# A change to a kernel

A Trainium2 kernel in Tile for eight cores. Each change is traced through the code before it is run; then its result is given, and at the end why.

## The inputs

From the reference program:

~~~python
kernel_name = 'mk_flamingo_gated_d1_seqx_r8_ee8ec2'
~~~

The reference program's inputs, by name, type and shape, before any split over the cores:

~~~text
x: bfloat16 [32, 128, 128]
ctx_1024: bfloat16 [32, 128, 128]
g_xattn: bfloat16 [1]
g_ffn: bfloat16 [1]
L0_xattn_Wqkv: bfloat16 [128, 384]
L0_xattn_bqkv: bfloat16 [384]
L0_xattn_Wqkv_aux: bfloat16 [128, 384]
L0_xattn_bqkv_aux: bfloat16 [384]
L0_xattn_Wo: bfloat16 [128, 128]
L0_xattn_bo: bfloat16 [128]
L0_xattn_g: bfloat16 [16]
L0_ffn_gate_w: bfloat16 [64, 128]
L0_ffn_gate_bias: bfloat16 [64]
L0_ffn_We_gate: bfloat16 [64, 128, 64]
L0_ffn_We_up: bfloat16 [64, 128, 64]
L0_ffn_We_down: bfloat16 [64, 64, 128]
L0_ffn_Ws_gate: bfloat16 [128, 64]
L0_ffn_Ws_up: bfloat16 [128, 64]
L0_ffn_Ws_down: bfloat16 [64, 128]
~~~

## The kernel

This version passes the check below.

~~~python
from contextlib import ExitStack
import concourse.bass as bass
import concourse.tile as tile
from concourse import mybir
from concourse.kernels.custom_comms.operand import get_peer_info
from concourse.libnrt import ArmIdentity
ACT = mybir.ActivationFunctionType
ALU = mybir.AluOpType
AX = mybir.AxisListType
ENG = mybir.EngineType
F32 = mybir.dt.float32
BF = mybir.dt.bfloat16
I32 = mybir.dt.int32
NB = 4
H = 16
DH = 8
D = 128
E = 64
NP = 32
NH = 2
HB = NB // NH
SCALE = 1.0 / (DH ** 0.5)
def input_shard_spec():
    c = ("core_a", "core_b", "hbm")
    return {"x": (c, None, None), "ctx_1024": (c, None, None)}
def _root_of(arm, n):
    want = arm.logical - arm.logical % 8
    base = int(arm) - int(arm) % 8
    for k in range(base, base + 8):
        a = ArmIdentity(k, n=n)
        if a.logical == want:
            return a
    raise AssertionError
def kernel(tc: tile.TileContext, ins: dict, outs: list) -> None:
    nc = tc.nc
    out = outs[0]
    ctx = ExitStack()
    with ctx:
        ctx.enter_context(nc.allow_low_precision(reason="bf16 operands"))
        cst = ctx.enter_context(tc.sbuf_pool(name="cst", bufs=1))
        wrk = ctx.enter_context(tc.sbuf_pool(name="wrk", bufs=2))
        moe = ctx.enter_context(tc.sbuf_pool(name="moe", bufs=6))
        dram = ctx.enter_context(tc.tile_pool(name="dram", bufs=1, space=bass.MemoryType.DRAM))
        pbig = ctx.enter_context(tc.psum_pool(name="pbig", bufs=3))
        pm = ctx.enter_context(tc.psum_pool(name="pm", bufs=2))
        def big(dt=F32, n=512):
            return pbig.tile([128, 2, n], dt, name="big", tag="big")
        def misc(shape, dt=F32):
            return pm.tile(shape, dt, name="misc", tag="m")
        x_sb = cst.tile([128, NH, 2, D], BF, name="x_sb")
        c_sb = cst.tile([128, NH, 2, D], BF, name="c_sb")
        wq = cst.tile([128, 384], BF, name="wq")
        wa = cst.tile([128, 384], BF, name="wa")
        bcol = cst.tile([128, 2, 2], BF, name="bcol")
        bv = cst.tile([128, 2, D], BF, name="bv")
        bo = cst.tile([128, D], BF, name="bo")
        wo = cst.tile([128, D], BF, name="wo")
        gw = cst.tile([64, D], BF, name="gw")
        gb = cst.tile([128, E], BF, name="gb")
        gh = cst.tile([128, H], BF, name="gh")
        gx = cst.tile([128, 2], BF, name="gx")
        wg = cst.tile([128, E + 2, 64], BF, name="wg")
        wu = cst.tile([128, E + 2, 64], BF, name="wu")
        wd = cst.tile([128, NP + 1, D], BF, name="wd")
        def tok(ap):
            return ap.rearrange("b t d -> (b t) d").rearrange("(h p i) d -> p h (i d)", h=NH, i=2)
        def flat(t, h):
            return t[:, h].rearrange("p i d -> p (i d)")
        xin, cin = tok(ins["x"][:, :, :]), tok(ins["ctx_1024"][:, :, :])
        nc.sync.dma_start(out=flat(x_sb, 0), in_=xin[:, 0])
        nc.scalar.dma_start(out=c_sb[:].rearrange("p h i d -> p h (i d)"), in_=cin)
        nc.sync.dma_start(out=wq[:], in_=ins["L0_xattn_Wqkv"][:, :])
        nc.scalar.dma_start(out=wa[:], in_=ins["L0_xattn_Wqkv_aux"][:, :])
        for s, n in enumerate(("L0_xattn_bqkv", "L0_xattn_bqkv_aux")):
            nc.sync.dma_start(out=bcol[:, s, :], in_=ins[n][0:256].rearrange("(c p) -> p c", p=128))
        nc.sync.dma_start(out=gh[:], in_=ins["L0_xattn_g"][None, :].to_broadcast([128, H]))
        nc.sync.dma_start(out=flat(x_sb, 1), in_=xin[:, 1])
        nc.sync.dma_start(out=gx[:, 0:1], in_=ins["g_xattn"][None, :].to_broadcast([128, 1]))
        nc.sync.dma_start(out=gx[:, 1:2], in_=ins["g_ffn"][None, :].to_broadcast([128, 1]))
        for s, n in enumerate(("L0_xattn_bqkv", "L0_xattn_bqkv_aux")):
            nc.sync.dma_start(out=bv[:, s, :], in_=ins[n][256:384][None, :].to_broadcast([128, D]))
        nc.sync.dma_start(out=gw[:], in_=ins["L0_ffn_gate_w"][:, :])
        nc.sync.dma_start(out=bo[:], in_=ins["L0_xattn_bo"][None, :].to_broadcast([128, D]))
        nc.sync.dma_start(out=wo[:], in_=ins["L0_xattn_Wo"][:, :])
        nc.sync.dma_start(out=gb[:], in_=ins["L0_ffn_gate_bias"][None, :].to_broadcast([128, E]))
        nc.sync.dma_start(out=wg[:, E, :], in_=ins["L0_ffn_Ws_gate"][:, :])
        nc.sync.dma_start(out=wu[:, E, :], in_=ins["L0_ffn_Ws_up"][:, :])
        nc.sync.dma_start(out=wd[0:64, NP, :], in_=ins["L0_ffn_Ws_down"][:, :])
        for q in range(4):
            es = slice(q * 16, (q + 1) * 16)
            ps = slice(q * 8, (q + 1) * 8)
            nc.sync.dma_start(out=wg[:, es, :], in_=ins["L0_ffn_We_gate"][es, :, :].rearrange("e h f -> h e f"))
            nc.sync.dma_start(out=wu[:, es, :], in_=ins["L0_ffn_We_up"][es, :, :].rearrange("e h f -> h e f"))
            nc.sync.dma_start(out=wd[:, ps, :],
                              in_=ins["L0_ffn_We_down"][es, :, :].rearrange("(p two) f h -> (two f) p h", two=2))
        identb = cst.tile([128, 128], BF, name="identb")
        identf = cst.tile([128, 128], F32, name="identf")
        nc.vector.memset(identb[:], 0.0)
        mhalf = cst.tile([128, 2], F32, name="mhalf")
        nc.vector.memset(mhalf[:], -0.5)
        nc.gpsimd.affine_select(out=identb[:], in_=identb[:], compare_op=ALU.not_equal, fill=1.0, base=0,
                                pattern=[[-1, 128]], channel_multiplier=1)
        pidx = cst.tile([128, 1], I32, name="pidx")
        nc.gpsimd.iota(pidx[:], pattern=[[0, 1]], base=0, channel_multiplier=1)
        nc.gpsimd.memset(wg[:, E + 1, :], 0.0)
        nc.gpsimd.memset(wu[:, E + 1, :], 0.0)
        nc.gpsimd.memset(wd[64:128, NP, :], 0.0)
        jidx = cst.tile([128, 1], I32, name="jidx")
        jf = cst.tile([128, 1], F32, name="jf")
        jm = cst.tile([128, 4], BF, name="jm")
        warm = cst.tile([128, 1], F32, name="warm")
        nc.scalar.activation(warm[:], mhalf[:, 0:1], ACT.Exp)
        xnT = cst.tile([128, NB, 128], BF, name="xnT")
        cT = cst.tile([128, NB, 128], BF, name="cT")
        qbd = cst.tile([128, NB, 4, 128], BF, name="qbd")
        kT = cst.tile([128, 2, NB, 128], BF, name="kT")
        vau = cst.tile([128, 2, NB, H, DH + 1], BF, name="vau")
        xb = cst.tile([128, NH, 2, D], F32, name="xb")
        x1 = cst.tile([128, NH, 2, D], F32, name="x1")
        xhT = cst.tile([128, NH, 2, 128], BF, name="xhT")
        cwb = cst.tile([128, NH, NP, 256], BF, name="cwb")
        fin = cst.tile([128, NH, 2, D], BF, name="fin")
        every = cst.tile([128, 8, NH, 256], BF, name="every")
        for s in range(2):
            nc.vector.memset(vau[:, s, :, :, DH], 1.0)
        bcf = cst.tile([128, 2, 2], F32, name="bcf")
        gt = cst.tile([128, H], F32, name="gt")
        gate = cst.tile([128, 2, H], F32, name="gate")
        tg = cst.tile([128, 2], F32, name="tg")
        def ln_stats(src):
            st = wrk.tile([128, 2, 6], F32, name="st", tag="st")
            mv = wrk.tile([128, 2, 2], F32, name="mv", tag="mv")
            ve = wrk.tile([128, 2], F32, name="ve", tag="ve")
            rs = wrk.tile([128, 2], F32, name="rs", tag="rs")
            for i in range(2):
                nc.vector.bn_stats(st[:, i, :], src[:, i, :])
            for i in range(2):
                nc.vector.bn_aggr(mv[:, i, :], st[:, i, :])
            nc.vector.tensor_scalar(ve[:], mv[:, :, 1], 1e-5, None, op0=ALU.add)
            nc.gpsimd.tensor_tensor(rs[:], ve[:], mhalf[:], op=ALU.pow)
            return mv, rs
        def ln_apply(src, dst, mv, rs):
            for i in range(2):
                nc.vector.tensor_scalar(dst[:, i, :], src[:, i, :], mv[:, i, 0:1], rs[:, i:i + 1],
                                        op0=ALU.subtract, op1=ALU.mult)
        def t2(ap):
            return ap.rearrange("p (b t) -> p b t", b=HB)
        def evac_t(engine, dst, pt, h):
            o = dst[:, 2 * h:2 * h + 2, :].rearrange("d b (i p) -> d i b p", i=2)
            engine(o, pt[:].rearrange("d i (b p) -> d i b p", b=2))
        def project_v(sidx, src, w, h, pv):
            for b in range(HB):
                nc.tensor.matmul(pv[:, b * 128:(b + 1) * 128], lhsT=src[:, 2 * h + b, :], rhs=w[:, 256:384],
                                 start=True, stop=True)
        def evac_v(sidx, h, pv):
            nc.vector.tensor_tensor(vau[:, sidx, 2 * h:2 * h + 2, :, 0:DH],
                                    pv.rearrange("p (b h d) -> p b h d", b=HB, h=H),
                                    gate[:, sidx, :].unsqueeze(1).unsqueeze(3).to_broadcast([128, HB, H, DH]), op=ALU.mult)
        def ctx_kv(h):
            bs = slice(2 * h, 2 * h + 2)
            pt = misc([128, 2, 128], BF)
            for i in range(2):
                nc.tensor.transpose(pt[:, i, :], c_sb[:, h, i, :], identb[:])
            evac_t(nc.scalar.copy, cT, pt, h)
            ps = big()
            nc.tensor.matmul(ps[:, 0, 0:256], lhsT=wa[:, 128:256], rhs=cT[:, bs, :], start=True, stop=True)
            project_v(1, cT, wa, h, ps[:, 1, 0:256])
            return ps
        def ctx_k(h, ps):
            nc.scalar.activation(kT[:, 1, 2 * h:2 * h + 2, :], t2(ps[:, 0, 0:256]), ACT.Identity, bias=bcf[:, 1, 1:2])
        def x_T(h, xn):
            pt = misc([128, 2, 128], BF)
            for i in range(2):
                nc.tensor.transpose(pt[:, i, :], xn[:, i, :], identb[:])
            evac_t(nc.vector.tensor_copy, xnT, pt, h)
        def x_q(h):
            bs = slice(2 * h, 2 * h + 2)
            ps = big()
            nc.tensor.matmul(ps[:, 0, 0:256], lhsT=wq[:, 0:128], rhs=xnT[:, bs, :], start=True, stop=True)
            nc.tensor.matmul(ps[:, 1, 0:256], lhsT=wq[:, 128:256], rhs=xnT[:, bs, :], start=True, stop=True)
            qT = wrk.tile([128, 2, 128], BF, name="qT", tag="qT")
            nc.vector.tensor_scalar(qT[:], t2(ps[:, 0, 0:256]), bcf[:, 0, 0:1], None, op0=ALU.add)
            for b in range(2):
                nc.vector.tensor_tensor(qbd[:, 2 * h + b], qT[:, b].unsqueeze(1).to_broadcast([128, 4, 128]),
                                        jm[:].unsqueeze(2).to_broadcast([128, 4, 128]), op=ALU.mult)
            return ps
        def x_k(h, ps):
            o, i = kT[:, 0, 2 * h:2 * h + 2, :], t2(ps[:, 1, 0:256])
            if h == 0:
                nc.scalar.activation(o, i, ACT.Identity, bias=bcf[:, 0, 1:2])
            else:
                nc.vector.tensor_scalar(o, i, bcf[:, 0, 1:2], None, op0=ALU.add)
        def x_v(h):
            pv = misc([128, 256])
            project_v(0, xnT, wq, h, pv[:])
            evac_v(0, h, pv[:])
        dsv = cst.tile([128, NB, 2 * H], F32, name="dsv")
        atT = {}
        def attention(b):
            h, k2 = divmod(b, HB)
            if k2 == 0:
                atT[h] = wrk.tile([128, 2, 128], BF, name="atT", tag="atT")
            o = misc([128, 2, H, DH + 1])
            for s in (1, 0):
                for c in range(2):
                    ps = big()
                    for k in range(2):
                        i = c * 2 + k
                        r = slice(32 * i, 32 * i + 32)
                        nc.tensor.matmul(ps[:, k, :], lhsT=kT[r, s, b, :], rhs=qbd[r, b, :, :], start=True, stop=True)
                    e = moe.tile([128, 8, 128], BF, name="e", tag="e")
                    nc.scalar.activation(e[:], ps[:].rearrange("p a n -> p (a n)"), ACT.Exp)
                    for hh in range(8):
                        hd = c * 8 + hh
                        nc.tensor.matmul(o[:, s, hd, :], lhsT=e[:, hh, :], rhs=vau[:, s, b, hd, :], start=True, stop=True)
            combine(b, o)
        def combine(b, o):
            h, k2 = divmod(b, HB)
            of = o[:].rearrange("p s h e -> p (s h) e")
            nc.vector.reciprocal(dsv[:, b, :], of[:, :, DH])
            t = wrk.tile([128, 2, H * DH], F32, name="t", tag="t")
            nc.vector.tensor_tensor(t[:].rearrange("p s (h d) -> p (s h) d", d=DH), of[:, :, 0:DH],
                                    dsv[:, b, :].unsqueeze(2).to_broadcast([128, 2 * H, DH]), op=ALU.mult)
            at = wrk.tile([128, D], BF, name="at", tag="at")
            nc.vector.tensor_tensor(at[:], t[:, 0], t[:, 1], op=ALU.add)
            pt = misc([128, 128], BF)
            nc.tensor.transpose(pt[:], at[:], identb[:])
            nc.vector.tensor_copy(atT[h][:, :, k2 * 64:(k2 + 1) * 64], pt[:].rearrange("c (i p) -> c i p", i=2))
        def outproj(h):
            pw = misc([128, 2, D])
            for i in range(2):
                nc.tensor.matmul(pw[:, i, :], lhsT=atT[h][:, i, :], rhs=wo[:], start=True, stop=True)
            nc.vector.scalar_tensor_tensor(x1[:, h], pw[:], tg[:, 0:1], xb[:, h], op0=ALU.mult, op1=ALU.add)
        def route(h):
            xf = wrk.tile([128, HB, D], F32, name="xf", tag="xf")
            ln_apply(x1[:, h], xf, *ln_stats(x1[:, h]))
            pt = misc([128, HB, 128])
            for i in range(HB):
                nc.tensor.transpose(pt[:, i, :], xf[:, i, :], identf[:])
            xl = wrk.tile([128, HB, 128], BF, name="xl", tag="xl")
            nc.vector.tensor_copy(xhT[:, h], pt[:])
            nc.vector.tensor_tensor(xl[:], pt[:], xhT[:, h], op=ALU.subtract)
            pl = misc([128, HB, E])
            for i in range(HB):
                nc.tensor.matmul(pl[:, i, :], lhsT=xhT[:, h, i, :], rhs=gwT[:], start=True, stop=False)
                nc.tensor.matmul(pl[:, i, :], lhsT=xl[:, i, :], rhs=gwT[:], start=False, stop=True)
            sg = wrk.tile([128, HB, E], F32, name="sg", tag="sg")
            nc.scalar.activation(sg[:], pl[:], ACT.Tanh, scale=0.5)
            nc.vector.tensor_scalar(sg[:], sg[:], 0.5, 0.5, op0=ALU.mult, op1=ALU.add)
            sc = wrk.tile([128, HB, E], F32, name="sc", tag="sc")
            nc.vector.tensor_tensor(sc[:], sg[:], gbf[:].unsqueeze(1).to_broadcast([128, HB, E]), op=ALU.add)
            gs = wrk.tile([128, HB, 8], F32, name="gs", tag="gs")
            g8 = wrk.tile([128, HB, 8, 8], F32, name="g8", tag="g8")
            t8 = wrk.tile([128, HB, 8], F32, name="t8", tag="t8")
            gm = wrk.tile([128, HB, 8], F32, name="gm", tag="gm")
            for i in range(HB):
                for g in range(8):
                    nc.vector.max(g8[:, i, g, :], sc[:, i, g * 8:(g + 1) * 8])
            nc.vector.tensor_tensor(gs[:], g8[:, :, :, 0], g8[:, :, :, 1], op=ALU.add)
            for i in range(HB):
                nc.vector.max(t8[:, i, :], gs[:, i, :])
                nc.vector.tensor_scalar(gm[:, i, :], gs[:, i, :], t8[:, i, 3:4], None, op0=ALU.is_ge)
            nc.vector.tensor_scalar(gm[:], gm[:], 1e30, -1e30, op0=ALU.mult, op1=ALU.add)
            mk = wrk.tile([128, HB, E], F32, name="mk", tag="mk")
            nc.vector.tensor_tensor(mk[:].rearrange("p b (g e) -> p (b g) e", g=8),
                                    sc[:].rearrange("p b (g e) -> p (b g) e", g=8),
                                    gm[:].rearrange("p b g -> p (b g)").unsqueeze(2).to_broadcast([128, HB * 8, 8]), op=ALU.add)
            m8 = wrk.tile([128, HB, 8], F32, name="m8", tag="m8")
            w = wrk.tile([128, HB, E], F32, name="w", tag="w")
            den = wrk.tile([128, HB], F32, name="den", tag="den")
            for i in range(HB):
                nc.vector.max(m8[:, i, :], mk[:, i, :])
                nc.vector.scalar_tensor_tensor(w[:, i, :], mk[:, i, :], m8[:, i, 7:8], sg[:, i, :],
                                               op0=ALU.is_ge, op1=ALU.mult, accum_out=den[:, i:i + 1])
            rd = wrk.tile([128, HB], F32, name="rd", tag="rd")
            nc.vector.tensor_scalar(rd[:], den[:], 1e-20, None, op0=ALU.add)
            nc.vector.reciprocal(rd[:], rd[:])
            wb = wrk.tile([128, HB, E], BF, name="wb", tag="wb")
            for i in range(HB):
                nc.vector.tensor_scalar(wb[:, i, :], w[:, i, :], rd[:, i:i + 1], 2.5, op0=ALU.mult, op1=ALU.mult)
            pt = misc([64, HB, 128], BF)
            for i in range(HB):
                nc.tensor.transpose(pt[:, i, :], wb[:, i, :], identb[:])
            wT = wrk.tile([64, HB * 128], BF, name="wT", tag="wT")
            nc.vector.tensor_copy(wT[:], pt[:].rearrange("e b t -> e (b t)"))
            wdr = dram.tile([E, HB * 128], BF, name=f"wdr{h}")
            nc.sync.dma_start(out=wdr[:], in_=wT[:])
            for q in range(4):
                for two in range(2):
                    src = wdr[:].rearrange("(p two) t -> two p t", two=2)[two, q * 8:(q + 1) * 8, :]
                    nc.sync.dma_start(out=cwb[two * 64:two * 64 + 64, h, q * 8:(q + 1) * 8, :],
                                      in_=src.unsqueeze(0).to_broadcast([64, 8, HB * 128]))
        def experts(h):
            N = 256
            y = misc([128, 2, D])
            groups = [(NP,)] + [(2 * g, 2 * g + 1) for g in range(NP // 2)]
            first = True
            for gi, prs in enumerate(groups):
                pg = big()
                n = len(prs)
                for t, w in ((0, wg), (1, wu)):
                    for k, p in enumerate(prs):
                        nc.tensor.matmul(pg[:, t, k * N:(k + 1) * N], lhsT=w[:, 2 * p:2 * p + 2, :].rearrange("h e f -> h (e f)"),
                                         rhs=xhT[:, h], start=True, stop=True)
                s = moe.tile([128, 2, N], BF, name="s", tag="s")
                nc.scalar.activation(s[:, 0:n, :], pg[:, 0, 0:n * N].rearrange("p (k t) -> p k t", k=n), ACT.Silu)
                u = moe.tile([128, 2, N], BF, name="u", tag="u")
                uin = pg[:, 1, 0:n * N].rearrange("p (k t) -> p k t", k=n)
                if gi % 3 == 2:
                    uc = moe.tile([128, 2, N], BF, name="uc", tag="uc")
                    nc.scalar.copy(uc[:], uin)
                    uin = uc[:]
                nc.vector.tensor_tensor(u[:, 0:n, :], uin, s[:, 0:n, :], op=ALU.mult)
                if n == 2:
                    hm = moe.tile([128, 2, N], BF, name="hm", tag="hm")
                    eng = nc.gpsimd if gi % 3 and gi < len(groups) - 2 else nc.vector
                    eng.tensor_tensor(hm[:], u[:], cwb[:, h, prs[0]:prs[0] + 2, :], op=ALU.mult)
                else:
                    hm = u
                for k, p in enumerate(prs):
                    for i in range(HB):
                        last = gi == len(groups) - 1 and k == n - 1
                        nc.tensor.matmul(y[:, i, :], lhsT=hm[:, k, i * 128:(i + 1) * 128], rhs=wd[:, p, :],
                                         start=first, stop=last, skip_group_check=True)
                        first = False
                yield
            nc.vector.scalar_tensor_tensor(fin[:, h], y[:], tg[:, 1:2], x1[:, h], op0=ALU.mult, op1=ALU.add)
        gwT = cst.tile([128, E], BF, name="gwT")
        gbf = cst.tile([128, E], F32, name="gbf")
        def prepare():
            nc.scalar.activation(tg[:], gx[:], ACT.Tanh)
            nc.gpsimd.tensor_copy(identf[:], identb[:])
            nc.gpsimd.tensor_copy(gbf[:], gb[:])
            ptg = misc([128, E], BF)
            nc.tensor.transpose(ptg[:], gw[:], identb[0:64, 0:64])
            nc.vector.tensor_copy(gwT[:], ptg[:])
            bg = cst.tile([128, 2, D], F32, name="bg")
            for s in range(2):
                nc.gpsimd.tensor_tensor(bg[:, s, :].rearrange("p (h d) -> p h d", d=DH),
                                        bv[:, s, :].rearrange("p (h d) -> p h d", d=DH),
                                        gate[:, s, :].unsqueeze(2).to_broadcast([128, H, DH]), op=ALU.mult)
            bs = cst.tile([128, D], BF, name="bs")
            nc.gpsimd.tensor_tensor(bs[:], bg[:, 0], bg[:, 1], op=ALU.add)
            pt = misc([128, 128], BF)
            nc.tensor.transpose(pt[:], bs[:], identb[:])
            bT = cst.tile([128, 128], BF, name="bT")
            nc.vector.tensor_copy(bT[:], pt[:])
            pc = misc([128, D])
            nc.tensor.matmul(pc[:], lhsT=bT[:], rhs=wo[:], start=True, stop=True)
            crow = cst.tile([128, D], F32, name="crow")
            nc.vector.tensor_tensor(crow[:], pc[:], bo[:], op=ALU.add)
            nc.vector.tensor_scalar(crow[:], crow[:], tg[:, 0:1], None, op0=ALU.mult)
            for h in range(NH):
                nc.gpsimd.tensor_tensor(xb[:, h], x_sb[:, h], crow[:].unsqueeze(1).to_broadcast([128, 2, D]), op=ALU.add)
        n_arm = 128
        with tc.collective(replica_groups=[list(range(8))], shared_outs=[every[:]], sems=NH) as cc:
            def ship(h):
                ov = out[:, :, :].rearrange("(r b) t d -> r (b t) d", r=8)[:, h * 256:(h + 1) * 256, :]
                ov = ov.rearrange("r (p i) d -> p r (i d)", i=2)
                for arm in tc.SwitchCoreId([ENG.Pool, ENG.SP], n=n_arm):
                    root = _root_of(arm, n_arm)
                    rank = arm.logical % 8
                    if rank:
                        pi = get_peer_info(arm.pa, root.pa)
                        cc.remote_dma(every[:, rank, h, :], flat(fin, h), remote_sem=cc.sems[h],
                                      pid=pi.peer_pid, routing_id=pi.peer_routing_id, dma_engine_mask=pi.peer_dma_mask)
                    else:
                        total = 0
                        for k in range(int(arm) - int(arm) % 8, int(arm) - int(arm) % 8 + 8):
                            a = ArmIdentity(k, n=n_arm)
                            if k != int(arm):
                                total += bin(get_peer_info(a.pa, root.pa).peer_dma_mask).count("1")
                        if h == 0:
                            cc.wait_entry_barrier(synchronizes=[every[:]])
                        nc.sync.dma_start(out=ov[:, 0], in_=flat(fin, h))
                        cc.wait_inc(cc.sems[h], total, acquire=[every[:, :, h, :]])
                        nc.sync.dma_start(out=ov[:, 1:8], in_=every[:, 1:8, h, :])
            with tc.manual_schedule(engines={ENG.Activation, ENG.DVE, ENG.Pool}):
                l0 = ln_stats(x_sb[:, 0])
                nc.vector.tensor_scalar(jidx[:], pidx[:], 3, 3, op0=ALU.logical_shift_right, op1=ALU.bitwise_and)
                nc.vector.tensor_copy(jf[:], jidx[:])
                for j in range(4):
                    nc.vector.tensor_scalar(jm[:, j:j + 1], jf[:], float(j), SCALE, op0=ALU.is_equal, op1=ALU.mult)
                c0 = ctx_kv(0)
                xn0 = wrk.tile([128, 2, D], BF, name="xn", tag="xn")
                ln_apply(x_sb[:, 0], xn0, *l0)
                nc.vector.tensor_copy(bcf[:], bcol[:])
                ctx_k(0, c0)
                x_T(0, xn0)
                p0 = x_q(0)
                x_k(0, p0)
                nc.scalar.activation(gt[:], gh[:], ACT.Tanh, scale=0.5)
                for k in range(2):
                    nc.vector.tensor_scalar(gate[:, k, :], gt[:], k - 0.5, 0.5, op0=ALU.mult, op1=ALU.add)
                evac_v(1, 0, c0[:, 1, 0:256])
                x_v(0)
                l1 = ln_stats(x_sb[:, 1])
                xn1 = wrk.tile([128, 2, D], BF, name="xn", tag="xn")
                ln_apply(x_sb[:, 1], xn1, *l1)
                attention(0)
                x_T(1, xn1)
                p1 = x_q(1)
                x_k(1, p1)
                x_v(1)
                c1 = ctx_kv(1)
                ctx_k(1, c1)
                evac_v(1, 1, c1[:, 1, 0:256])
            with tc.manual_schedule(engines={ENG.Activation}):
                attention(1)
                prepare()
                outproj(0)
                attention(2)
                route(0)
                attention(3)
                outproj(1)
                e0 = experts(0)
                for _ in range(4):
                    next(e0)
                route(1)
                for _ in e0:
                    pass
                ship(0)
                for _ in experts(1):
                    pass
                ship(1)
~~~

## The check

Each version is built for the chip and then run in the instruction-level simulator with its race detector on. The run must end, and the outputs must be finite and agree with the reference within bounds. A version can fail by a data race, a semaphore race, a deadlock, NaN or inf, wrong values, a read of memory that it has not written, or a refusal by the build. The simulator fills memory that was never written with NaN and refuses most reads of bytes that still belong to an earlier tile. Tile gives a tile its slot at its first write; tiles of one tag take their slots in the order in which the code first writes them, while other ready work may be reordered; a deadlock over slots is found when the kernel is built.

## Change 1, to the kernel above

~~~diff
--- before.py
+++ after.py
@@ -39,12 +39,14 @@
         ctx.enter_context(nc.allow_low_precision(reason="bf16 operands"))
         cst = ctx.enter_context(tc.sbuf_pool(name="cst", bufs=1))
         wrk = ctx.enter_context(tc.sbuf_pool(name="wrk", bufs=2))
-        moe = ctx.enter_context(tc.sbuf_pool(name="moe", bufs=6))
+        moe = ctx.enter_context(tc.sbuf_pool(name="moe", bufs=3))
+        hmp = ctx.enter_context(tc.sbuf_pool(name="hmp", bufs=8))
         dram = ctx.enter_context(tc.tile_pool(name="dram", bufs=1, space=bass.MemoryType.DRAM))
         pbig = ctx.enter_context(tc.psum_pool(name="pbig", bufs=3))
-        pm = ctx.enter_context(tc.psum_pool(name="pm", bufs=2))
-        def big(dt=F32, n=512):
-            return pbig.tile([128, 2, n], dt, name="big", tag="big")
+        pm = ctx.enter_context(tc.psum_pool(name="pm", bufs=1))
+        po = ctx.enter_context(tc.psum_pool(name="po", bufs=1))
+        def big():
+            return pbig.tile([128, 2, 512], F32, name="big", tag="big")
         def misc(shape, dt=F32):
             return pm.tile(shape, dt, name="misc", tag="m")
         x_sb = cst.tile([128, NH, 2, D], BF, name="x_sb")
@@ -148,84 +150,103 @@
         def evac_t(engine, dst, pt, h):
             o = dst[:, 2 * h:2 * h + 2, :].rearrange("d b (i p) -> d i b p", i=2)
             engine(o, pt[:].rearrange("d i (b p) -> d i b p", b=2))
-        def project_v(sidx, src, w, h, pv):
-            for b in range(HB):
-                nc.tensor.matmul(pv[:, b * 128:(b + 1) * 128], lhsT=src[:, 2 * h + b, :], rhs=w[:, 256:384],
-                                 start=True, stop=True)
-        def evac_v(sidx, h, pv):
-            nc.vector.tensor_tensor(vau[:, sidx, 2 * h:2 * h + 2, :, 0:DH],
-                                    pv.rearrange("p (b h d) -> p b h d", b=HB, h=H),
-                                    gate[:, sidx, :].unsqueeze(1).unsqueeze(3).to_broadcast([128, HB, H, DH]), op=ALU.mult)
-        def ctx_kv(h):
-            bs = slice(2 * h, 2 * h + 2)
-            pt = misc([128, 2, 128], BF)
+        def transpose2(src, ident, dt):
+            pt = misc([128, 2, 128], dt)
             for i in range(2):
-                nc.tensor.transpose(pt[:, i, :], c_sb[:, h, i, :], identb[:])
-            evac_t(nc.scalar.copy, cT, pt, h)
-            ps = big()
-            nc.tensor.matmul(ps[:, 0, 0:256], lhsT=wa[:, 128:256], rhs=cT[:, bs, :], start=True, stop=True)
-            project_v(1, cT, wa, h, ps[:, 1, 0:256])
-            return ps
-        def ctx_k(h, ps):
-            nc.scalar.activation(kT[:, 1, 2 * h:2 * h + 2, :], t2(ps[:, 0, 0:256]), ACT.Identity, bias=bcf[:, 1, 1:2])
-        def x_T(h, xn):
-            pt = misc([128, 2, 128], BF)
-            for i in range(2):
-                nc.tensor.transpose(pt[:, i, :], xn[:, i, :], identb[:])
-            evac_t(nc.vector.tensor_copy, xnT, pt, h)
-        def x_q(h):
+                nc.tensor.transpose(pt[:, i, :], src[:, i, :], ident[:])
+            return pt
+        def project(src, w, h, with_q):
             bs = slice(2 * h, 2 * h + 2)
             ps = big()
-            nc.tensor.matmul(ps[:, 0, 0:256], lhsT=wq[:, 0:128], rhs=xnT[:, bs, :], start=True, stop=True)
-            nc.tensor.matmul(ps[:, 1, 0:256], lhsT=wq[:, 128:256], rhs=xnT[:, bs, :], start=True, stop=True)
+            if with_q:
+                nc.tensor.matmul(ps[:, 0, 0:256], lhsT=w[:, 0:128], rhs=src[:, bs, :], start=True, stop=True)
+            nc.tensor.matmul(ps[:, 0, 256:512], lhsT=w[:, 128:256], rhs=src[:, bs, :], start=True, stop=True)
+            for b in range(HB):
+                nc.tensor.matmul(ps[:, 1, b * 128:(b + 1) * 128], lhsT=src[:, 2 * h + b, :], rhs=w[:, 256:384],
+                                 start=True, stop=True)
+            return ps
+        def evac_v(k, h, ps):
+            nc.vector.tensor_tensor(vau[:, k, 2 * h:2 * h + 2, :, 0:DH],
+                                    ps[:, 1, 0:256].rearrange("p (b h d) -> p b h d", b=HB, h=H),
+                                    gate[:, k, :].unsqueeze(1).unsqueeze(3).to_broadcast([128, HB, H, DH]), op=ALU.mult)
+        def evac_k(k, h, ps, act):
+            o, i = kT[:, k, 2 * h:2 * h + 2, :], t2(ps[:, 0, 256:512])
+            if act:
+                nc.scalar.activation(o, i, ACT.Identity, bias=bcf[:, k, 1:2])
+            else:
+                nc.vector.tensor_scalar(o, i, bcf[:, k, 1:2], None, op0=ALU.add)
+        def evac_q(ps):
             qT = wrk.tile([128, 2, 128], BF, name="qT", tag="qT")
             nc.vector.tensor_scalar(qT[:], t2(ps[:, 0, 0:256]), bcf[:, 0, 0:1], None, op0=ALU.add)
-            for b in range(2):
-                nc.vector.tensor_tensor(qbd[:, 2 * h + b], qT[:, b].unsqueeze(1).to_broadcast([128, 4, 128]),
-                                        jm[:].unsqueeze(2).to_broadcast([128, 4, 128]), op=ALU.mult)
-            return ps
-        def x_k(h, ps):
-            o, i = kT[:, 0, 2 * h:2 * h + 2, :], t2(ps[:, 1, 0:256])
-            if h == 0:
-                nc.scalar.activation(o, i, ACT.Identity, bias=bcf[:, 0, 1:2])
-            else:
-                nc.vector.tensor_scalar(o, i, bcf[:, 0, 1:2], None, op0=ALU.add)
-        def x_v(h):
-            pv = misc([128, 256])
-            project_v(0, xnT, wq, h, pv[:])
-            evac_v(0, h, pv[:])
-        dsv = cst.tile([128, NB, 2 * H], F32, name="dsv")
+            return qT
+        def mask_q(b, qT):
+            nc.vector.tensor_tensor(qbd[:, b], qT[:, b % 2].unsqueeze(1).to_broadcast([128, 4, 128]),
+                                    jm[:].unsqueeze(2).to_broadcast([128, 4, 128]), op=ALU.mult)
+        def project_second():
+            mv, rs = ln_stats(x_sb[:, 1])
+            yield
+            xn = wrk.tile([128, 2, D], BF, name="xn", tag="xn")
+            ln_apply(x_sb[:, 1], xn, mv, rs)
+            yield
+            pt = transpose2(xn, identb, BF)
+            evac_t(nc.vector.tensor_copy, xnT, pt, 1)
+            yield
+            ps = project(xnT, wq, 1, True)
+            qT = evac_q(ps)
+            evac_k(0, 1, ps, False)
+            evac_v(0, 1, ps)
+            yield
+            pt = transpose2(c_sb[:, 1], identb, BF)
+            evac_t(nc.vector.tensor_copy, cT, pt, 1)
+            mask_q(2, qT)
+            yield
+            pc = project(cT, wa, 1, False)
+            evac_k(1, 1, pc, False)
+            evac_v(1, 1, pc)
+            mask_q(3, qT)
+        rcp = cst.tile([128, NB, 2 * H], F32, name="rcp")
         atT = {}
-        def attention(b):
+        units = [(b, k, c) for b in range(NB) for k in (1, 0) for c in range(2)]
+        sps, es, ots = {}, {}, {}
+        def scores(n):
+            if n >= len(units):
+                return
+            b, k, c = units[n]
+            sps[n] = big()
+            for m in range(2):
+                r = slice(32 * (2 * c + m), 32 * (2 * c + m) + 32)
+                nc.tensor.matmul(sps[n][:, m, :], lhsT=kT[r, k, b, :], rhs=qbd[r, b, :, :], start=True, stop=True)
+        def exps(n):
+            es[n] = moe.tile([128, 8, 128], BF, name="e", tag="e")
+            nc.scalar.activation(es[n][:], sps.pop(n)[:].rearrange("p a n -> p (a n)"), ACT.Exp)
+        def values(n):
+            b, k, c = units[n]
+            if b not in ots:
+                ots[b] = po.tile([128, 2, H, DH + 1], F32, name="o", tag="o")
+            e = es.pop(n)
+            for m in range(8):
+                hd = 8 * c + m
+                nc.tensor.matmul(ots[b][:, k, hd, :], lhsT=e[:, m, :], rhs=vau[:, k, b, hd, :], start=True, stop=True)
+        def combine(b):
             h, k2 = divmod(b, HB)
             if k2 == 0:
                 atT[h] = wrk.tile([128, 2, 128], BF, name="atT", tag="atT")
-            o = misc([128, 2, H, DH + 1])
-            for s in (1, 0):
-                for c in range(2):
-                    ps = big()
-                    for k in range(2):
-                        i = c * 2 + k
-                        r = slice(32 * i, 32 * i + 32)
-                        nc.tensor.matmul(ps[:, k, :], lhsT=kT[r, s, b, :], rhs=qbd[r, b, :, :], start=True, stop=True)
-                    e = moe.tile([128, 8, 128], BF, name="e", tag="e")
-                    nc.scalar.activation(e[:], ps[:].rearrange("p a n -> p (a n)"), ACT.Exp)
-                    for hh in range(8):
-                        hd = c * 8 + hh
-                        nc.tensor.matmul(o[:, s, hd, :], lhsT=e[:, hh, :], rhs=vau[:, s, b, hd, :], start=True, stop=True)
-            combine(b, o)
-        def combine(b, o):
-            h, k2 = divmod(b, HB)
-            of = o[:].rearrange("p s h e -> p (s h) e")
-            nc.vector.reciprocal(dsv[:, b, :], of[:, :, DH])
+            of = ots[b][:].rearrange("p s h e -> p (s h) e")
+            nc.vector.reciprocal(rcp[:, b, :], of[:, :, DH])
             t = wrk.tile([128, 2, H * DH], F32, name="t", tag="t")
             nc.vector.tensor_tensor(t[:].rearrange("p s (h d) -> p (s h) d", d=DH), of[:, :, 0:DH],
-                                    dsv[:, b, :].unsqueeze(2).to_broadcast([128, 2 * H, DH]), op=ALU.mult)
+                                    rcp[:, b, :].unsqueeze(2).to_broadcast([128, 2 * H, DH]), op=ALU.mult)
             at = wrk.tile([128, D], BF, name="at", tag="at")
             nc.vector.tensor_tensor(at[:], t[:, 0], t[:, 1], op=ALU.add)
+            yield
             pt = misc([128, 128], BF)
             nc.tensor.transpose(pt[:], at[:], identb[:])
             nc.vector.tensor_copy(atT[h][:, :, k2 * 64:(k2 + 1) * 64], pt[:].rearrange("c (i p) -> c i p", i=2))
+            yield
+            if k2 == HB - 1:
+                outproj(h)
+                yield
+                yield from route(h)
         def outproj(h):
             pw = misc([128, 2, D])
             for i in range(2):
@@ -233,20 +254,26 @@
             nc.vector.scalar_tensor_tensor(x1[:, h], pw[:], tg[:, 0:1], xb[:, h], op0=ALU.mult, op1=ALU.add)
         def route(h):
             xf = wrk.tile([128, HB, D], F32, name="xf", tag="xf")
-            ln_apply(x1[:, h], xf, *ln_stats(x1[:, h]))
+            mv, rs = ln_stats(x1[:, h])
+            yield
+            ln_apply(x1[:, h], xf, mv, rs)
+            yield
             pt = misc([128, HB, 128])
             for i in range(HB):
                 nc.tensor.transpose(pt[:, i, :], xf[:, i, :], identf[:])
             xl = wrk.tile([128, HB, 128], BF, name="xl", tag="xl")
             nc.vector.tensor_copy(xhT[:, h], pt[:])
             nc.vector.tensor_tensor(xl[:], pt[:], xhT[:, h], op=ALU.subtract)
+            yield
             pl = misc([128, HB, E])
             for i in range(HB):
                 nc.tensor.matmul(pl[:, i, :], lhsT=xhT[:, h, i, :], rhs=gwT[:], start=True, stop=False)
                 nc.tensor.matmul(pl[:, i, :], lhsT=xl[:, i, :], rhs=gwT[:], start=False, stop=True)
             sg = wrk.tile([128, HB, E], F32, name="sg", tag="sg")
+            yield
             nc.scalar.activation(sg[:], pl[:], ACT.Tanh, scale=0.5)
             nc.vector.tensor_scalar(sg[:], sg[:], 0.5, 0.5, op0=ALU.mult, op1=ALU.add)
+            yield
             sc = wrk.tile([128, HB, E], F32, name="sc", tag="sc")
             nc.vector.tensor_tensor(sc[:], sg[:], gbf[:].unsqueeze(1).to_broadcast([128, HB, E]), op=ALU.add)
             gs = wrk.tile([128, HB, 8], F32, name="gs", tag="gs")
@@ -254,17 +281,21 @@
             t8 = wrk.tile([128, HB, 8], F32, name="t8", tag="t8")
             gm = wrk.tile([128, HB, 8], F32, name="gm", tag="gm")
             for i in range(HB):
+                yield
                 for g in range(8):
                     nc.vector.max(g8[:, i, g, :], sc[:, i, g * 8:(g + 1) * 8])
+            yield
             nc.vector.tensor_tensor(gs[:], g8[:, :, :, 0], g8[:, :, :, 1], op=ALU.add)
             for i in range(HB):
                 nc.vector.max(t8[:, i, :], gs[:, i, :])
                 nc.vector.tensor_scalar(gm[:, i, :], gs[:, i, :], t8[:, i, 3:4], None, op0=ALU.is_ge)
             nc.vector.tensor_scalar(gm[:], gm[:], 1e30, -1e30, op0=ALU.mult, op1=ALU.add)
+            yield
             mk = wrk.tile([128, HB, E], F32, name="mk", tag="mk")
             nc.vector.tensor_tensor(mk[:].rearrange("p b (g e) -> p (b g) e", g=8),
                                     sc[:].rearrange("p b (g e) -> p (b g) e", g=8),
                                     gm[:].rearrange("p b g -> p (b g)").unsqueeze(2).to_broadcast([128, HB * 8, 8]), op=ALU.add)
+            yield
             m8 = wrk.tile([128, HB, 8], F32, name="m8", tag="m8")
             w = wrk.tile([128, HB, E], F32, name="w", tag="w")
             den = wrk.tile([128, HB], F32, name="den", tag="den")
@@ -272,12 +303,14 @@
                 nc.vector.max(m8[:, i, :], mk[:, i, :])
                 nc.vector.scalar_tensor_tensor(w[:, i, :], mk[:, i, :], m8[:, i, 7:8], sg[:, i, :],
                                                op0=ALU.is_ge, op1=ALU.mult, accum_out=den[:, i:i + 1])
+            yield
             rd = wrk.tile([128, HB], F32, name="rd", tag="rd")
             nc.vector.tensor_scalar(rd[:], den[:], 1e-20, None, op0=ALU.add)
             nc.vector.reciprocal(rd[:], rd[:])
             wb = wrk.tile([128, HB, E], BF, name="wb", tag="wb")
             for i in range(HB):
                 nc.vector.tensor_scalar(wb[:, i, :], w[:, i, :], rd[:, i:i + 1], 2.5, op0=ALU.mult, op1=ALU.mult)
+            yield
             pt = misc([64, HB, 128], BF)
             for i in range(HB):
                 nc.tensor.transpose(pt[:, i, :], wb[:, i, :], identb[:])
@@ -290,45 +323,60 @@
                     src = wdr[:].rearrange("(p two) t -> two p t", two=2)[two, q * 8:(q + 1) * 8, :]
                     nc.sync.dma_start(out=cwb[two * 64:two * 64 + 64, h, q * 8:(q + 1) * 8, :],
                                       in_=src.unsqueeze(0).to_broadcast([64, 8, HB * 128]))
-        def experts(h):
-            N = 256
-            y = misc([128, 2, D])
-            groups = [(NP,)] + [(2 * g, 2 * g + 1) for g in range(NP // 2)]
-            first = True
-            for gi, prs in enumerate(groups):
-                pg = big()
-                n = len(prs)
-                for t, w in ((0, wg), (1, wu)):
-                    for k, p in enumerate(prs):
-                        nc.tensor.matmul(pg[:, t, k * N:(k + 1) * N], lhsT=w[:, 2 * p:2 * p + 2, :].rearrange("h e f -> h (e f)"),
-                                         rhs=xhT[:, h], start=True, stop=True)
-                s = moe.tile([128, 2, N], BF, name="s", tag="s")
-                nc.scalar.activation(s[:, 0:n, :], pg[:, 0, 0:n * N].rearrange("p (k t) -> p k t", k=n), ACT.Silu)
-                u = moe.tile([128, 2, N], BF, name="u", tag="u")
-                uin = pg[:, 1, 0:n * N].rearrange("p (k t) -> p k t", k=n)
-                if gi % 3 == 2:
-                    uc = moe.tile([128, 2, N], BF, name="uc", tag="uc")
-                    nc.scalar.copy(uc[:], uin)
-                    uin = uc[:]
-                nc.vector.tensor_tensor(u[:, 0:n, :], uin, s[:, 0:n, :], op=ALU.mult)
-                if n == 2:
-                    hm = moe.tile([128, 2, N], BF, name="hm", tag="hm")
-                    eng = nc.gpsimd if gi % 3 and gi < len(groups) - 2 else nc.vector
-                    eng.tensor_tensor(hm[:], u[:], cwb[:, h, prs[0]:prs[0] + 2, :], op=ALU.mult)
-                else:
-                    hm = u
-                for k, p in enumerate(prs):
-                    for i in range(HB):
-                        last = gi == len(groups) - 1 and k == n - 1
-                        nc.tensor.matmul(y[:, i, :], lhsT=hm[:, k, i * 128:(i + 1) * 128], rhs=wd[:, p, :],
-                                         start=first, stop=last, skip_group_check=True)
-                        first = False
-                yield
-            nc.vector.scalar_tensor_tensor(fin[:, h], y[:], tg[:, 1:2], x1[:, h], op0=ALU.mult, op1=ALU.add)
+        NG = NP // 2 + 1
+        glist = [(h, g) for h in range(NH) for g in range(NG)]
+        gus, ss, us, hms = {}, {}, {}, {}
+        ybox = []
+        def pairs_of(g):
+            return (NP,) if g == 0 else (2 * g - 2, 2 * g - 1)
+        def gate_up(n):
+            if n >= len(glist):
+                return
+            h, g = glist[n]
+            gus[n] = big()
+            for t, w in ((0, wg), (1, wu)):
+                for k, p in enumerate(pairs_of(g)):
+                    nc.tensor.matmul(gus[n][:, t, k * 256:(k + 1) * 256],
+                                     lhsT=w[:, 2 * p:2 * p + 2, :].rearrange("h e f -> h (e f)"),
+                                     rhs=xhT[:, h], start=True, stop=True)
+        def silu_mul(n, copy):
+            h, g = glist[n]
+            w = 256 * len(pairs_of(g))
+            gu = gus.pop(n)
+            s = moe.tile([128, 512], BF, name="s", tag="s")
+            nc.scalar.activation(s[:, 0:w], gu[:, 0, 0:w], ACT.Silu)
+            uin = gu[:, 1, 0:w]
+            if copy:
+                uc = moe.tile([128, 512], BF, name="uc", tag="uc")
+                nc.scalar.copy(uc[:, 0:w], uin)
+                uin = uc[:, 0:w]
+            us[n] = hmp.tile([128, 512], BF, name="u", tag="u")
+            nc.vector.tensor_tensor(us[n][:, 0:w], uin, s[:, 0:w], op=ALU.mult)
+        def weigh(n, pool):
+            h, g = glist[n]
+            if g == 0:
+                hms[n] = us.pop(n)
+                return
+            hms[n] = hmp.tile([128, 512], BF, name="hm", tag="hm")
+            p = pairs_of(g)[0]
+            eng = nc.gpsimd if pool else nc.vector
+            eng.tensor_tensor(hms[n][:], us.pop(n)[:], cwb[:, h, p:p + 2, :].rearrange("p k t -> p (k t)"), op=ALU.mult)
+        def down(n):
+            h, g = glist[n]
+            if not ybox:
+                ybox.append(po.tile([128, NH, 2, D], F32, name="y", tag="o"))
+            y = ybox[0]
+            hm = hms.pop(n)
+            prs = pairs_of(g)
+            for k, p in enumerate(prs):
+                for i in range(2):
+                    nc.tensor.matmul(y[:, h, i, :], lhsT=hm[:, k * 256 + i * 128:k * 256 + (i + 1) * 128], rhs=wd[:, p, :],
+                                     start=n == 0 and k == 0 and i == 0, stop=g == NG - 1 and k == 1, skip_group_check=True)
+            if g == NG - 1:
+                nc.vector.scalar_tensor_tensor(fin[:, h], y[:, h], tg[:, 1:2], x1[:, h], op0=ALU.mult, op1=ALU.add)
         gwT = cst.tile([128, E], BF, name="gwT")
         gbf = cst.tile([128, E], F32, name="gbf")
         def prepare():
-            nc.scalar.activation(tg[:], gx[:], ACT.Tanh)
             nc.gpsimd.tensor_copy(identf[:], identb[:])
             nc.gpsimd.tensor_copy(gbf[:], gb[:])
             ptg = misc([128, E], BF)
@@ -339,12 +387,16 @@
                 nc.gpsimd.tensor_tensor(bg[:, s, :].rearrange("p (h d) -> p h d", d=DH),
                                         bv[:, s, :].rearrange("p (h d) -> p h d", d=DH),
                                         gate[:, s, :].unsqueeze(2).to_broadcast([128, H, DH]), op=ALU.mult)
+            yield
             bs = cst.tile([128, D], BF, name="bs")
             nc.gpsimd.tensor_tensor(bs[:], bg[:, 0], bg[:, 1], op=ALU.add)
+            yield
+            yield
             pt = misc([128, 128], BF)
             nc.tensor.transpose(pt[:], bs[:], identb[:])
             bT = cst.tile([128, 128], BF, name="bT")
             nc.vector.tensor_copy(bT[:], pt[:])
+            yield
             pc = misc([128, D])
             nc.tensor.matmul(pc[:], lhsT=bT[:], rhs=wo[:], start=True, stop=True)
             crow = cst.tile([128, D], F32, name="crow")
@@ -354,72 +406,88 @@
                 nc.gpsimd.tensor_tensor(xb[:, h], x_sb[:, h], crow[:].unsqueeze(1).to_broadcast([128, 2, D]), op=ALU.add)
         n_arm = 128
         with tc.collective(replica_groups=[list(range(8))], shared_outs=[every[:]], sems=NH) as cc:
-            def ship(h):
-                ov = out[:, :, :].rearrange("(r b) t d -> r (b t) d", r=8)[:, h * 256:(h + 1) * 256, :]
-                ov = ov.rearrange("r (p i) d -> p r (i d)", i=2)
+            def ship():
+                ovs = [out[:, :, :].rearrange("(r b) t d -> r (b t) d", r=8)[:, h * 256:(h + 1) * 256, :]
+                       .rearrange("r (p i) d -> p r (i d)", i=2) for h in range(NH)]
                 for arm in tc.SwitchCoreId([ENG.Pool, ENG.SP], n=n_arm):
                     root = _root_of(arm, n_arm)
                     rank = arm.logical % 8
                     if rank:
                         pi = get_peer_info(arm.pa, root.pa)
-                        cc.remote_dma(every[:, rank, h, :], flat(fin, h), remote_sem=cc.sems[h],
-                                      pid=pi.peer_pid, routing_id=pi.peer_routing_id, dma_engine_mask=pi.peer_dma_mask)
+                        for h in range(NH):
+                            cc.remote_dma(every[:, rank, h, :], flat(fin, h), remote_sem=cc.sems[h],
+                                          pid=pi.peer_pid, routing_id=pi.peer_routing_id, dma_engine_mask=pi.peer_dma_mask)
                     else:
                         total = 0
                         for k in range(int(arm) - int(arm) % 8, int(arm) - int(arm) % 8 + 8):
                             a = ArmIdentity(k, n=n_arm)
                             if k != int(arm):
                                 total += bin(get_peer_info(a.pa, root.pa).peer_dma_mask).count("1")
-                        if h == 0:
-                            cc.wait_entry_barrier(synchronizes=[every[:]])
-                        nc.sync.dma_start(out=ov[:, 0], in_=flat(fin, h))
-                        cc.wait_inc(cc.sems[h], total, acquire=[every[:, :, h, :]])
-                        nc.sync.dma_start(out=ov[:, 1:8], in_=every[:, 1:8, h, :])
-            with tc.manual_schedule(engines={ENG.Activation, ENG.DVE, ENG.Pool}):
+                        cc.wait_entry_barrier(synchronizes=[every[:]])
+                        for h in range(NH):
+                            nc.sync.dma_start(out=ovs[h][:, 0], in_=flat(fin, h))
+                            cc.wait_inc(cc.sems[h], total, acquire=[every[:, :, h, :]])
+                            nc.sync.dma_start(out=ovs[h][:, 1:8], in_=every[:, 1:8, h, :])
+            jobs = []
+            def step():
+                for j in list(jobs):
+                    try:
+                        next(j)
+                    except StopIteration:
+                        jobs.remove(j)
+            with tc.manual_schedule(engines={ENG.Activation, ENG.DVE, ENG.Pool, ENG.PE}):
                 l0 = ln_stats(x_sb[:, 0])
                 nc.vector.tensor_scalar(jidx[:], pidx[:], 3, 3, op0=ALU.logical_shift_right, op1=ALU.bitwise_and)
                 nc.vector.tensor_copy(jf[:], jidx[:])
                 for j in range(4):
                     nc.vector.tensor_scalar(jm[:, j:j + 1], jf[:], float(j), SCALE, op0=ALU.is_equal, op1=ALU.mult)
-                c0 = ctx_kv(0)
+                evac_t(nc.scalar.copy, cT, transpose2(c_sb[:, 0], identb, BF), 0)
+                pc = project(cT, wa, 0, False)
                 xn0 = wrk.tile([128, 2, D], BF, name="xn", tag="xn")
                 ln_apply(x_sb[:, 0], xn0, *l0)
                 nc.vector.tensor_copy(bcf[:], bcol[:])
-                ctx_k(0, c0)
-                x_T(0, xn0)
-                p0 = x_q(0)
-                x_k(0, p0)
+                evac_k(1, 0, pc, True)
                 nc.scalar.activation(gt[:], gh[:], ACT.Tanh, scale=0.5)
+                evac_t(nc.vector.tensor_copy, xnT, transpose2(xn0, identb, BF), 0)
+                px = project(xnT, wq, 0, True)
+                qT0 = evac_q(px)
+                evac_k(0, 0, px, True)
+                nc.scalar.activation(tg[:], gx[:], ACT.Tanh)
+                mask_q(0, qT0)
+                scores(0)
                 for k in range(2):
                     nc.vector.tensor_scalar(gate[:, k, :], gt[:], k - 0.5, 0.5, op0=ALU.mult, op1=ALU.add)
-                evac_v(1, 0, c0[:, 1, 0:256])
-                x_v(0)
-                l1 = ln_stats(x_sb[:, 1])
-                xn1 = wrk.tile([128, 2, D], BF, name="xn", tag="xn")
-                ln_apply(x_sb[:, 1], xn1, *l1)
-                attention(0)
-                x_T(1, xn1)
-                p1 = x_q(1)
-                x_k(1, p1)
-                x_v(1)
-                c1 = ctx_kv(1)
-                ctx_k(1, c1)
-                evac_v(1, 1, c1[:, 1, 0:256])
-            with tc.manual_schedule(engines={ENG.Activation}):
-                attention(1)
-                prepare()
-                outproj(0)
-                attention(2)
-                route(0)
-                attention(3)
-                outproj(1)
-                e0 = experts(0)
-                for _ in range(4):
-                    next(e0)
-                route(1)
-                for _ in e0:
-                    pass
-                ship(0)
-                for _ in experts(1):
-                    pass
-                ship(1)
+                evac_v(1, 0, pc)
+                evac_v(0, 0, px)
+                mask_q(1, qT0)
+                scores(1)
+                jobs.append(project_second())
+                for n in range(len(units)):
+                    scores(n + 2)
+                    exps(n)
+                    step()
+                    if n >= 1:
+                        values(n - 1)
+                    if n >= 4 and n % 4 == 0:
+                        jobs.append(combine(n // 4 - 1))
+                    if n == 3:
+                        jobs.append(prepare())
+                    step()
+                gate_up(0)
+                values(len(units) - 1)
+                jobs.append(combine(NB - 1))
+                gate_up(1)
+                CL, DL = 5, 7
+                NT = len(glist)
+                for n in range(NT + DL):
+                    gate_up(n + 2)
+                    if n < NT:
+                        silu_mul(n, n % 2 == 1 and n < NT - 2)
+                    step()
+                    if 0 <= n - CL < NT:
+                        m = n - CL
+                        weigh(m, m % 3 != 0 and m < NT - 6)
+                    if 0 <= n - DL < NT:
+                        down(n - DL)
+                    step()
+                ship()
~~~

### Trace

1. Hunks, in order.
- Pools: `moe` 6→3, new `hmp` (8), `pm` 2→1, new PSUM pool `po` (1); `big()` loses its arguments.
- Projections: `transpose2`, `project`, `evac_v/k/q`, `mask_q`, and the generator `project_second`. K moves to `ps[:,0,256:512]`, V to `ps[:,1,0:256]`.
- Attention: units `(b,k,c)` with `scores`, `exps`, `values`; `o` lives in tag "o"; `combine` yields and chains to `outproj` and `route`.
- `route` and `prepare` gain yields; the `tg` Tanh moves to the prologue.
- Experts: `gate_up`, `silu_mul`, `weigh`, `down`; `y` is `[128,NH,2,D]` in tag "o".
- `ship` runs once for both halves.
- One manual schedule covers Activation, DVE, Pool and PE.

2. PSUM space. A `big` tile is 2×512×4 = 4096 B, two banks; three slots take 6. `pm` takes 1 (largest tile 2×128×4 = 1024 B). `po`: `o` is 2×16×9×4 = 1152 B and `y` is 2×2×128×4 = 2048 B, one bank. The total is 8 of 8. SBUF: `moe` was 6×(2048+4×1024) = 36864 B; `moe` plus `hmp` is now 3×(2048+2×1024)+8×2048 = 28672 B. It shrinks.

3. With four engines in written order, a slot wait is safe when every access of the old tile is written before the new tile's first write. The question for each tag is whether a yield breaks that.

4. Tag "big", prologue: `pc`, `px`, `scores(0)` fill three slots. `scores(1)` needs one back; `evac_k(1,0,pc,True)` and `evac_v(1,0,pc)` stand above it. At n=0 `scores(2)` takes the slot of `px`, whose last read `evac_v(0,0,px)` also stands above. At n=1, `scores(3)` takes the slot of unit 0, read by `exps(0)`. The second step then calls `project` after `exps(1)`; live are units 2, 3 and this tile. At n=2 `scores(4)` takes that tile's slot, evacuated within the same generator segment; `project` in the second step takes unit 2's slot after `exps(2)`. At n=3 `scores(5)` reuses it. Later only two units stay ahead. No cycle.

5. Timetable of jobs, two steps per n. `project_second`: n=0 stats, normalise; n=1 transpose, project; n=2 context transpose with `mask_q(2)`, then project with `mask_q(3)`. `scores(8)`, the first of b=2, is written at n=6, so `kT` and `qbd` for b=2 and b=3 precede their reads.
`prepare` is appended at n=3: `ptg` at 3B, `bs` at 4A, empty 4B, `pt` at 5A, `pc` and `xb` at 5B. `combine(0)`: reads `o` at 4B, transpose at 5A, ends 5B. `combine(1)`: 8B, 9A, `outproj(0)` at 9B, where `xb` exists from 5B and `tg` from the prologue.

6. Tag "m", one slot. Nearly every `misc` tile is written and evacuated in one segment: `pt` with `tensor_copy`, `pc` with `crow`, `pw` with `x1`. The exception is `pl`: a yield stands between its matmuls and `nc.scalar.activation(sg[:], pl[:]...`. Can another job write a `misc` tile in the gap? For `route(0)`: stats 10A, apply 10B, `xhT` 11A, `pl` 11B, Tanh 12A. `combine(2)` is appended at n=12 after that first step, so the gap holds only `values(10)`-class work, `scores(14)` and `exps(12)`, none in tag "m". For `route(1)` in the expert loop: `combine(3)` first at 0A, transpose 0B, `outproj(1)` 1A, stats 1B, apply 2A, `xhT` 2B, `pl` 3A, Tanh 3B. `route(0)` ended at 0A, so it is alone. Closed by the job list.

7. Tag "o", one slot. `values(4)`, the first write of `ots[1]`, is at n=5; `of` of batch 0 is read at 4B. `values(8)` at n=9 follows 8B; `values(12)` at 13 follows 12B. For `y`: `down(0)` is at n=7, after `combine(3)` read `ots[3]` at 0A. Each `combine(b)` is appended after `values(4b+3)`, so it reads a full tile, `[:, :, DH]` included.

8. Accumulation in `y`. `start=n == 0 and k == 0 and i == 0` is true once. The Trainium skill's page PSUM — Partial Sum Buffer says that flag clears the bits of the whole 2 KiB bank on the written quadrants, and that a later matmul without it overwrites clear columns and adds to set ones. Output covers 128 partitions, all four quadrants. Columns 0–127 are started; 128–255 and the h=1 columns 256–511 find clear bits and overwrite once, then add. No second start destroys h=0. At m=16 DVE reads `y[:,0]` and PE next writes `y[:,1]`, same bank; these are tracked as one bank of one tensor and serialised.

9. Expert tags. "big": `gate_up(0)`, `(1)`, `(2)` fill three slots; `gate_up(3)` at n=1 follows `silu_mul(0)`. "u": tile n is read at n+5 by `weigh`, except g=0, where `hms[n] = us.pop(n)` holds it until `down` at n+7. Tiles 0–7 are then live, eight of eight; is tile 8 early? It is written at n=8, `down(0)` at n=7. The same gap holds for n=17 and tile 25. "hm": written m+5, read m+7, three live. "e": two live of three. "s" and "uc" end within `silu_mul`.

10. Widths and contents. g=0 has w=256; `down` reads columns 0–255 only. g=16 gives pairs (30,31), NT=34, last trip n=40 gives `down(33)`. `hm` is written over all 512 columns from a full `u`. `cwb[:,0]` DMAs are written at 0A, first read by `weigh(1)` at n=6; `cwb[:,1]` at 7B, read by `weigh(18)` at n=23. `xhT[:,1]` at 2B, read by `gate_up(17)` at n=15. The unwritten `ps[:,0,0:256]` of the context projection is never read, as only `evac_q(px)` and `evac_q(ps)` read that part.

11. Banks and rows. `scores` sends the two row tiles to `[:,0]` and `[:,1]`, different banks; a slot is reused only after `exps`. `evac_q` on DVE and `evac_k` on Activation both read bank 0 of `px`; same-bank accesses of two engines are serialised. GpSimd touches only SBUF, `weigh`, `bg`, `bs` and `xb` included.

12. `wrk`, two slots. `mv` and `rs` cross one yield in `route`, and no other `ln_stats` is written in between. `qT` lives from 1B to 2B while `qT0` is done. `atT[0]` and `atT[1]` fit.

13. `ship`. Each sender raises `cc.sems[0]` and `cc.sems[1]` by separate `remote_dma`; the root waits `total` on each, and each covers its own half of `every`. The entry barrier still precedes both waits. Nothing waits on a sender, so no cycle appears. `SwitchCoreId` for Pool now sits under a manual schedule that includes Pool; its handling is not in the printed lines.

14. Weighing: no certain fault was found. The riskiest access is `pl` held across a yield in a one-slot tag; it is closed by `jobs.append(combine(n // 4 - 1))` standing after the first `step()` at n=12. Next is tag "u" at eight of eight, closed by `down(n - DL)` one trip ahead. The forecast is that the version passes, with the remaining doubt on the manual Pool order around `ship`.

Verdict before the run: it passes the check (chance of passing: 80 in 100).

### Result

The version passed the check.

## Why change 1 passed

A near version read memory that it had not written, or went out of bounds:

~~~text
concourse.bass_interp.WorkerFailure: Worker process crashed during simulation: 6 (exit code 1), 7 (exit code 1)
Worker 6 raised RuntimeError: Attempt to read data for sbuf tensor fin_190 (id: 38) accessed memory that's uninitialized
(The other workers' errors are in this exception's `raised`, and on stderr.)
~~~

From that version to this one:

~~~diff
--- before.py
+++ after.py
@@ -491,4 +491,3 @@
                         down(n - DL)
                     step()
-                    if n == NT - 2:
-                        ship()
+                ship()
~~~

The easiest place to break is the point where `ship()` is traced. It now sends both halves in one call, and its arms read `flat(fin, 0)` and `flat(fin, 1)`. Each half of `fin` has one writer, the `scalar_tensor_tensor` under `if g == NG - 1:` in `down`. With `NG` = 17, `NT` = 34 and `DL` = 7, `down(16)` writes half 0 at n=23 and `down(33)` writes half 1 at n=40, the last trip. The call after the loop therefore follows both writers in program order, and Tile has a write to order each DMA behind.

The near version called `ship()` under `if n == NT - 2:`, at n=32. The latest call there was `down(25)`, so half 1 had no writer yet. Tile derives dependencies from the accesses already traced, and it cannot make a read wait for a write traced later. The message names uninitialized `fin` but not the half. By the call point half 0 had its writer, `down(16)` at n=23, and only half 1 had none, so it is half 1, read by a `remote_dma` if worker 6 is a nonzero rank.

The rule comes from the code's order and the message. The kernel before the change called `ship(0)` after `e0` was exhausted and `ship(1)` after `experts(1)` was, so each half was written first.

On a chip. No chip run of this version is shown, and a pass in the simulator leaves that open.

The trace in hindsight. The forecast was right. The slot, bank and job timetables carried it, but step 13 never matched `fin`'s writers to `ship()`; step 10 had `down(33)` at n=40.

Step 6, "holds only `values(10)`-class work": `values(10)` precedes 11B and `values(11)` follows 12A, so the gap holds just `scores(14)` and `exps(12)`.

Step 9, "Tiles 0–7 are then live, eight of eight", repeated in 14: `weigh(1)` read tile 1 at n=6, so seven are live.

Step 13, "the root waits `total` on each" and "Nothing waits on a sender": `cc.wait_inc` only declares the count; the root's DMA reading `every` waits for it, hence for the senders.

The pass settles, for the simulator, step 13's doubt about `SwitchCoreId` under manual Pool order.

To carry over. When several sends are merged into one call or the call is moved in a software-pipelined loop, find the trip that writes the last half of each source, pipeline lag included, and check that the call is traced after it.
